# A change to a kernel

A Trainium2 kernel in raw Bass. Each change is traced through the code before it is run; then its result is given, and at the end why.

## The inputs

From the reference program:

~~~python
kernel_name = 'mk_gnn_ffn_d2_gnn_r8_52bdd5'
~~~

The reference program's inputs, by name, type and shape:

~~~text
x: float32 [6250, 256]
src: int32 [200000]
dst: int32 [200000]
edge_type_8: int32 [200000]
L0_gnn_weight: float32 [8, 256, 256]
L0_gnn_h_bias: float32 [256]
L0_gnn_loop_weight: float32 [256, 256]
L0_ffn_W_gat: float32 [256, 16]
L0_ffn_att_src: float32 [4, 4]
L0_ffn_att_dst: float32 [4, 4]
L0_ffn_b_gat: float32 [16]
L0_ffn_ln_gamma: float32 [16]
L0_ffn_ln_beta: float32 [16]
L0_ffn_W1: float32 [4, 256, 512]
L0_ffn_b1: float32 [4, 512]
L0_ffn_W2: float32 [4, 512, 256]
L0_ffn_b2: float32 [4, 256]
L0_ffn_edge_index: int32 [2, 131072]
L1_gnn_W_self: float32 [256, 256]
L1_gnn_W_neigh: float32 [256, 256]
L1_ffn_W_fx: float32 [256, 512]
L1_ffn_b_fx: float32 [512]
L1_ffn_W_x: float32 [256, 512]
L1_ffn_b_x: float32 [512]
L1_ffn_W_slice: float32 [64, 64]
L1_ffn_b_slice: float32 [64]
L1_ffn_W_q: float32 [64, 64]
L1_ffn_W_k: float32 [64, 64]
L1_ffn_W_v: float32 [64, 64]
L1_ffn_W_out: float32 [512, 256]
L1_ffn_b_out: float32 [256]
L1_ffn_temperature: float32 [1, 8, 1, 1]
~~~

## The kernel

This version passes the check below. Parts that the changes do not touch are left out, as marked.

~~~python
from contextlib import ExitStack
import concourse.bass as bass
from concourse import mybir
F32 = mybir.dt.float32
I32 = mybir.dt.int32
BF16 = mybir.dt.bfloat16
ALU = mybir.AluOpType
ACT = mybir.ActivationFunctionType
AX_X = mybir.AxisListType.X
RMAX = bass.bass_isa.ReduceOp.max
P = 128
D = 256
KH = D // P
N = 6250
NW = -(-N // P)
# ... lines 16 to 39 left out
GROUND = -(-GITEMS // P)
GSPACE = 8192
MAIN = -(-(GT * N // GSPACE + NW + 16) // TURN) * TURN
REST = GITEMS - MAIN
TRASH = NW
KEYBIT = 0x40000000
HALFW = 25
STEP = 12
PARTS = 3
DENSE = 6
DWINDOWS = (1, 2, 2, 4, 4, 4)
DSTEPS = (16, 8, 8, 8, 8, 8)
DWIDE = max(DWINDOWS)
LOGD = 14
DTILES = 1 << LOGD - 7
DGROUPS = DTILES // 2
DPARTS = (1 << LOGD) // FLAT
DLOWS = (DENSE << LOGD) // (GROUP * P)
HEADS, EXPERTS = 4, 4
HE = HEADS * EXPERTS
SRCW = HE + HEADS
DSTW = 2 * HEADS
FF = 512
NB = FF // P
ACCW = D + 1
BANK = 512
NOWHERE = 8191
# ... lines 67 to 72 stand in the diff
    body(0, 0)
    body(1, 1)
    with eng.Fori(1, NW // 2) as i:
        body(2 * i, 0)
        body(2 * i + 1, 1)
    body(NW - 1, 0)
def wait_if(eng, sem, value):
    if not isinstance(value, int) or value > 0:
        eng.wait_ge(sem, value)
class Named:
    pass
class Phase(ExitStack):
    def __init__(self, nc):
        super().__init__()
        self.nc, self.sems = nc, []
    def semaphore(self, name):
        self.sems.append(self.nc.alloc_semaphore(name))
        return self.sems[-1]
    def __exit__(self, *raised):
        out = super().__exit__(*raised)
        if raised[0] is None:
            self.nc.clear_and_free_semaphores(self.sems)
            self.nc.all_engine_barrier()
        return out
def stand(eng, sem, value, passed):
    if not isinstance(value, int) or value > 0:
        eng.wait_ge(sem, value)
        eng.sem_inc(passed, 1)
class Chain:
    def __init__(self, eng, sem):
        self.eng, self.sem, self.n = eng, sem, 0
# ... lines 104 to 108 left out
def constants(nc, b, m):
    with Phase(nc) as ctx:
        sem = lambda name: ctx.semaphore(name)
        sb = lambda name, shape, dt=F32: ctx.enter_context(nc.sbuf_tensor(name, shape, dt))
# ... lines 113 to 115 left out
        stored = sem("c_stored")
# ... lines 117 to 262 left out
def row_statistics(nc, b, use, counts=None, shifted=False):
    with Phase(nc) as ctx:
# ... lines 265 to 267 left out
        counted = ctx.semaphore(f"{use}_counted")
        combined = ctx.semaphore(f"{use}_combined")
        rooted = ctx.semaphore(f"{use}_rooted")
# ... lines 271 to 312 left out
    cut = lambda t: t[:, :].rearrange("p (a u b o c) -> p a u b o c", u=2, b=1 << (k - 1 - j), o=2, c=1 << j)
# ... lines 314 to 322 left out
    cut = lambda t: t[:, :].rearrange("p (a o c) -> p a o c", o=2, c=reach)
# ... lines 324 to 342 left out
def relation_table(nc, b, m):
# ... lines 344 to 357 left out
    with Phase(nc) as ctx:
        sem = lambda name: ctx.semaphore(name)
        sb = lambda name, shape, dt=F32: ctx.enter_context(nc.sbuf_tensor(name, shape, dt))
# ... lines 361 to 387 left out
        stored = [sem(f"r_stored{s}") for s in range(2)]
# ... lines 389 to 393 left out
        cleared = sem("r_cleared")
# ... lines 395 to 430 left out
        def _(eng):
# ... lines 432 to 437 left out
            eng.sem_inc(cleared, 1)
            for t in range(EARLY):
                if t >= RING:
                    eng.wait_ge(summed, t - RING + 1)
                    eng.sem_inc(cleared, 1)
# ... lines 443 to 445 left out
        def _(eng):
# ... lines 447 to 537 left out
            def add(g):
# ... lines 539 to 541 left out
                for side, mask in ((0, b.ewithin), (1, b.ebeyond)):
                    window = b.x[:, bass.ds(w + side, 1), :].rearrange("p a c -> p (a c)")
                    count = b.counted[:, bass.ds(w + side, 1)]
                    eng.scalar_tensor_tensor(window, sums[g % 2][:, 0:D], mask[:, g:g + 1], window,
                                             ALU.mult, ALU.add).then_inc(added, 1)
                    eng.scalar_tensor_tensor(count, sums[g % 2][:, D:ACCW], mask[:, g:g + 1], count,
# ... lines 548 to 563 left out
            for t in range(EARLY):
                if t % 2 == 0:
                    wait_if(eng, summed, t - RING + 1)
                    eng.tensor_scalar(onehot[t % RING][:, :], b.ramp[:, 0:P], b.edst[:, t:t + 1], None,
                                      ALU.is_equal).then_inc(matched[0], 1)
# ... lines 569 to 633 left out
        def _(eng):
# ... lines 635 to 649 left out
            def match(t):
                n = t // 2
                wait_if(eng, matched[1], n - 1)
                eng.activation(away[n % 2][:, :], b.ramp[:, 0:P], ACT.Abs, bias=b.edst[:, t:t + 1], scale=-1.0).then_inc(parted, 1)
                wait_if(eng, summed, t - RING + 1)
                eng.wait_ge(parted, n + 1)
                eng.activation(onehot[t % RING][:, :], away[n % 2][:, :], ACT.Relu, bias=b.ones[:, 0:1],
                               scale=-1.0).then_inc(matched[1], 1)
            for w in range(NW):
                if w % RUN >= MINE:
                    eng.activation(b.x[:, w, :], b.x[:, w, :], ACT.Identity, bias=b.shift[:, w:w + 1],
                                   scale=b.rstd[:, w:w + 1]).then_inc(normed[1], 1)
# ... lines 662 to 680 left out
def relation_sums(nc, b, m, table):
    ONEHOTS = BODY
    SUMS = 2
    SLOTS = (3, 11)
# ... lines 685 to 692 left out
    with Phase(nc) as ctx:
        sem = lambda name: ctx.semaphore(name)
        sb = lambda name, shape, dt=F32: ctx.enter_context(nc.sbuf_tensor(name, shape, dt))
# ... lines 696 to 726 left out
        laid = sem("e1_laid")
# ... lines 728 to 731 left out
        cleared = sem("e1_cleared")
# ... lines 733 to 745 left out
        stored = sem("d_stored")
# ... lines 747 to 816 left out
        def _(eng):
# ... lines 818 to 820 left out
            for t in range(TILES):
                if t >= BODY:
                    eng.wait_ge(summed, t - BODY + 1)
                    eng.sem_inc(cleared, 1)
# ... lines 825 to 827 left out
        def _(eng):
# ... lines 829 to 1007 left out
            def add(g):
# ... lines 1009 to 1014 left out
                for side, mask in ((0, b.within), (1, b.beyond)):
                    window = b.accs[:, bass.ds(w + side, 1), :].rearrange("p a c -> p (a c)")
                    eng.scalar_tensor_tensor(window, sums[g % SUMS][:, 0:ACCW], mask[:, n:n + 1], window,
                                             ALU.mult, ALU.add).then_inc(added, 1)
            def lay(c, f):
                eng.wait_ge(flipped, c * FILLS + f + 1)
                wait_if(eng, multiplied, c)
                eng.tensor_copy(turned[:, :, 2 * f * P:2 * (f + 1) * P],
                                turning[:, :].rearrange("p (k n) -> p k n", k=KH)).then_inc(laid, 1)
# ... lines 1024 to 1031 left out
            for t in range(TILES):
                wait_if(eng, summed, t - ONEHOTS + 1)
                eng.tensor_scalar(onehot[t % ONEHOTS][:, :], b.ramp[:, 0:P], b.edst[:, EARLY + t:EARLY + t + 1], None,
                                  ALU.is_equal).then_inc(matched, 1)
# ... lines 1036 to 1046 left out
                if t >= BODY and t % BODY in SLOTS:
# ... lines 1048 to 1053 left out
        def _(eng):
# ... lines 1055 to 1068 left out
            def put(c, f):
                if f < FILLS:
                    wait_if(eng, laid, c * FILLS + f)
# ... lines 1072 to 1077 left out
                if f == FILLS:
                    eng.wait_ge(laid, (c + 1) * FILLS)
# ... lines 1080 to 1103 left out
def neighbour_sums(nc, b, table):
# ... lines 1105 to 1107 left out
    AHEAD = 8
    LATER = 6
# ... lines 1110 to 1122 left out
    with Phase(nc) as ctx:
        sem = lambda name: ctx.semaphore(name)
        sb = lambda name, shape, dt=F32: ctx.enter_context(nc.sbuf_tensor(name, shape, dt))
# ... lines 1126 to 1138 left out
        cleared = sem("e2_cleared")
# ... lines 1140 to 1143 left out
        fetched = [sem(f"e2_fetched{s}") for s in range(AHEAD)]
# ... lines 1145 to 1153 left out
        def _(eng):
            for g in range(GROUPS):
# ... lines 1156 to 1158 left out
                eng.dma_start(loads[:, g % AHEAD, :], table[bass.ds(low, P), :]).then_inc(fetched[g % AHEAD], 16)
            for s in range(AHEAD):
                eng.wait_ge(fetched[s], 16 * (GROUPS // AHEAD))
        @block_ctx.scalar
        def _(eng):
            def mark(g):
                s = g % 2
                wait_if(eng, rowed, g - 1)
                for two in range(2):
                    c = column(2 * g + two)
                    eng.activation(away[s][:, two, :], b.ramp[:, 0:P], ACT.Abs, bias=b.dsrc[:, c:c + 1],
                                   scale=-1.0).then_inc(parted, 1)
                wait_if(eng, tallied, g - MARKS // 2 + 1)
                eng.wait_ge(parted, 2 * (g + 1))
                eng.activation(row[g % (MARKS // 2)][:, :, :], away[s][:, :, :], ACT.Relu, bias=b.ones[:, 0:1],
                               scale=-1.0).then_inc(rowed, 1)
# ... lines 1175 to 1186 left out
        def _(eng):
# ... lines 1188 to 1190 left out
            for t in range(TILES):
                if t >= BODY:
                    eng.wait_ge(summed, t - BODY + 1)
                    eng.sem_inc(cleared, 1)
# ... lines 1195 to 1197 left out
        def _(eng):
            a, k = Chain(eng, added), Chain(eng, taken)
            def add(g):
# ... lines 1201 to 1206 left out
                for side, mask in ((0, b.within), (1, b.beyond)):
                    window = b.accs[:, bass.ds(w + side, 1), 0:D].rearrange("p a c -> p (a c)")
                    a.did(eng.scalar_tensor_tensor(window, sums[g % 2][:, 0:D], mask[:, FROM // GROUP + g:FROM // GROUP + g + 1],
                                                   window, ALU.mult, ALU.add))
            def mark(g):
                wait_if(eng, tallied, g - MARKS // 2 + 1)
                for tile in (2 * g, 2 * g + 1):
                    eng.tensor_scalar(place[tile % MARKS][:, 0:wide(g) * P], rampw[:, 0:wide(g) * P],
                                      b.ddst[:, column(tile):column(tile) + 1], None, ALU.is_equal).then_inc(marked, 1)
# ... lines 1216 to 1226 left out
            for t in range(TILES):
                wait_if(eng, summed, t - ONEHOTS + 1)
                eng.tensor_scalar(onehot[t % ONEHOTS][:, :], b.ramp[:, 0:P], b.edst[:, FROM + t:FROM + t + 1], None,
                                  ALU.is_equal).then_inc(matched, 1)
                for g in groups_at[t]:
                    mark(g)
                    if g % DGROUPS == LATER and g > DGROUPS:
# ... lines 1234 to 1241 left out
        def _(eng):
# ... lines 1243 to 1251 left out
            def inner(g):
# ... lines 1253 to 1260 left out
                eng.wait_ge(fetched[g % AHEAD], 16 * (g // AHEAD + 1))
# ... lines 1262 to 1281 left out
def far_edges(nc, b, table, rows, use, reach, targets):
    with Phase(nc) as ctx:
        sem = lambda name: ctx.semaphore(name)
        sb = lambda name, shape, dt=F32: ctx.enter_context(nc.sbuf_tensor(name, shape, dt))
# ... lines 1286 to 1301 left out
        cleared = sem(f"{use}_cleared")
        passed = sem(f"{use}_passed")
        block = ctx.enter_context(nc.Block())
        @block.gpsimd
        def _(eng):
            far = eng.value_load(reach[0:1, 0:1], min_val=-NP, max_val=NP)
            eng.memset(got[:, D:ACCW], 1.0).then_inc(counted, 1)
            with eng.If(far > P - 1):
                eng.dma_start(edsti[:, :], targets).then_inc(brought, 16)
                with eng.Fori(0, NT) as t:
                    eng.wait_ge(indexed, t + 1)
                    eng.sem_inc(cleared, 1)
                    eng.indirect_dma_start(got[:, 0:D], None, table, bass.IndirectOffsetOnAxis(
                        ap=index[:, 0:1], axis=0)).then_inc(gathered, 16)
                eng.sem_inc(cleared, 1)
        @block.vector
        def _(eng):
            far = eng.value_load(reach[0:1, 0:1], min_val=-NP, max_val=NP)
            with eng.If(far > P - 1):
                eng.wait_ge(brought, 16)
                eng.sem_inc(added, 1)
                with eng.Fori(0, NT) as t:
# ... lines 1324 to 1330 left out
                    stand(eng, prepared, t * 2 + 2, passed)
                    with eng.Fori(0, NW) as w:
# ... lines 1333 to 1336 left out
                        eng.tensor_scalar(onehot[:, :], b.ramp[:, 0:P], shifted[:, 0:1], None,
                                          ALU.is_equal).then_inc(matched, 1)
# ... lines 1339 to 1344 left out
        def _(eng):
            far = eng.value_load(reach[0:1, 0:1], min_val=-NP, max_val=NP)
            eng.wait_ge(counted, 1)
            eng.sem_inc(cleared, 1)
            with eng.If(far > P - 1):
                eng.sem_inc(summed, 1)
                with eng.Fori(0, NT) as t:
                    eng.wait_ge(gathered, 16 * (t + 1))
                    eng.sem_inc(cleared, 1)
# ... lines 1354 to 1357 left out
                eng.sem_inc(cleared, 1)
def add_relations(nc, b, m):
    with Phase(nc) as ctx:
        bias = ctx.enter_context(nc.sbuf_tensor("a_bias", [P, D], F32))
        loaded = ctx.semaphore("a_loaded")
        done = ctx.semaphore("a_done")
        block = ctx.enter_context(nc.Block())
        @block.sync
        def _(eng):
            eng.dma_start(bias[:, :], m["h_bias"].rearrange("(a d) -> a d", a=1).broadcast_to([P, D])).then_inc(loaded, 16)
            eng.wait_ge(loaded, 16)
        @block.vector
        def _(eng):
# ... lines 1371 to 1376 left out
            v.did(eng.tensor_tensor(b.x[:, :, :], b.x[:, :, :],
                                    bias[:, :].unsqueeze(1).broadcast_to([P, NW, D]), ALU.add))
            v.settled()
def attention_inputs(nc, b, m, a):
    WAYS = 4
    AHEAD = 2
    with Phase(nc) as ctx:
        sem = lambda name: ctx.semaphore(name)
        sb = lambda name, shape, dt=F32: ctx.enter_context(nc.sbuf_tensor(name, shape, dt))
        wgat = sb("g_wgat", [P, KH, HE])
        att = sb("g_att", [P, 2, HE])
        xn = [sb(f"g_xn{s}", [P, D]) for s in range(WAYS)]
# ... lines 1389 to 1392 left out
        turned = [ctx.enter_context(nc.psum_tensor(f"g_turned{s}", [P, BANK], F32)) for s in range(WAYS)]
# ... lines 1394 to 1403 left out
        stored = sem("g_stored")
# ... lines 1405 to 1421 left out
        def _(eng):
# ... lines 1423 to 1427 left out
            for w in range(NW):
                wait_if(eng, transposed, w - WAYS + 1)
                eng.tensor_scalar(xn[w % WAYS][:, :], b.x[:, w, :], b.mean[:, w:w + 1], b.rstd[:, w:w + 1],
# ... lines 1431 to 1457 left out
        def _(eng):
            def turn(w):
                eng.wait_ge(normed, w + 1)
                wait_if(eng, copied, w - WAYS + 1)
                for k in range(KH):
                    mm = eng.transpose(turned[w % WAYS][:, k * P:(k + 1) * P], xn[w % WAYS][:, k * P:(k + 1) * P], b.ident[:, :])
# ... lines 1464 to 1478 left out
        def _(eng):
            for w in range(NW):
                eng.wait_ge(transposed, w + 1)
                eng.activation(b.xt[:, :, w * P:(w + 1) * P], turned[w % WAYS][:, 0:D].rearrange("p (k n) -> p k n", k=KH),
                               ACT.Copy).then_inc(copied, 1)
            eng.wait_ge(copied, NW)
def far_peaks(nc, b, a):
    with Phase(nc) as ctx:
        sem = lambda name: ctx.semaphore(name)
        sb = lambda name, shape, dt=F32: ctx.enter_context(nc.sbuf_tensor(name, shape, dt))
# ... lines 1489 to 1496 left out
        masked = sb("q_masked", [P, HEADS, P])
# ... lines 1498 to 1502 left out
        values = sb("q_values", [P, REST, SRCW])
# ... lines 1504 to 1512 left out
        cleared = sem("q_cleared")
        laid = sem("q_laid")
# ... lines 1515 to 1518 left out
        passed = sem("q_passed")
        raising = sem("q_raising")
        kept = sem("q_kept")
        chosen = sem("q_chosen")
        fetched = sem("q_fetched")
# ... lines 1524 to 1535 left out
        def _(eng):
# ... lines 1537 to 1540 left out
            eng.memset(values[:, :, HE:SRCW], 0.0).then_inc(numbered, 1)
            with eng.If(wide > 0):
                with eng.Fori(0, GITEMS) as t:
                    eng.wait_ge(indexed, t + 1)
                    eng.sem_inc(cleared, 1)
# ... lines 1546 to 1548 left out
                eng.sem_inc(cleared, 1)
                eng.dma_start(a.target_rows.rearrange("(w p) c -> p w c", p=P), trows[:, :, :]).then_inc(kept, 16)
                eng.wait_ge(kept, 16)
                with eng.Fori(0, REST) as t:
                    eng.wait_ge(chosen, 2 * t + 2)
                    eng.sem_inc(cleared, 1)
                    eng.indirect_dma_start(got[:, :], None, a.source_rows, bass.IndirectOffsetOnAxis(
                        ap=index[:, 0:1], axis=0)).then_inc(fetched, 16)
                    eng.indirect_dma_start(tgot[:, :], None, a.target_rows, bass.IndirectOffsetOnAxis(
                        ap=tindex[:, 0:1], axis=0)).then_inc(fetched, 16)
                eng.sem_inc(cleared, 1)
            eng.memset(top[0:1, 0:1], 0.0).then_inc(cleared, 1)
        @block.vector
        def _(eng):
            wide = eng.value_load(a.wide[0:1, 0:1], min_val=0, max_val=1)
            eng.wait_ge(numbered, 3)
            with eng.If(wide > 0):
                eng.tensor_copy(a.peak[:, :, :], a.rows[:, :, HE:SRCW]).then_inc(started, 1)
                eng.wait_ge(started, 1)
                with eng.Fori(0, GITEMS) as t:
# ... lines 1569 to 1572 left out
                    for h in range(HEADS + 1):
                        scale = got[:, HE + h:HE + h + 1] if h < HEADS else target[:, 0:1]
                        eng.tensor_scalar(diagonal[:, h, :], b.ident[:, :], scale, None,
                                          ALU.mult).then_inc(laid, 1)
# ... lines 1577 to 1579 left out
                    stand(eng, copied, 2 * (t + 1), passed)
                    with eng.Fori(0, NW) as w:
                        n = (t * NW + w) * STEPS
                        eng.tensor_scalar(match[:, :], across[:, HEADS, :], node[:, bass.ds(w, 1)], None,
                                          ALU.is_equal).then_inc(stepped, 1)
                        eng.wait_ge(stepped, n + 1)
                        eng.tensor_scalar(floor[:, :], match[:, :], 1.0, -LOWEST, ALU.subtract,
                                          ALU.mult).then_inc(stepped, 1)
                        for h in range(HEADS):
                            eng.tensor_tensor(masked[:, h, :], across[:, h, :], match[:, :],
                                              ALU.mult).then_inc(stepped, 1)
                        eng.wait_ge(stepped, n + 2 + HEADS)
                        eng.tensor_tensor(masked[:, :, :], masked[:, :, :],
# ... lines 1593 to 1595 left out
                        eng.tensor_reduce(top[:, :], masked[:, :, :], AX_X, ALU.max).then_inc(stepped, 1)
# ... lines 1597 to 1599 left out
                        stand(eng, stepped, n + 5 + HEADS, passed)
# ... lines 1601 to 1606 left out
                with eng.Fori(0, REST) as t:
                    eng.tensor_copy(index[:, :], a.esrc[:, bass.ds(t + MAIN, 1)]).then_inc(chosen, 1)
                    eng.tensor_scalar(tindex[:, :], a.edst[:, bass.ds(t + MAIN, 1)], float(NP - 1), None,
                                      ALU.min).then_inc(chosen, 1)
                    eng.wait_ge(fetched, 32 * t + 32)
                    eng.tensor_copy(values[:, bass.ds(t, 1), :].rearrange("p a c -> p (a c)"), got[:, :]).then_inc(brought, 1)
                    eng.tensor_copy(points[:, bass.ds(t, 1), :].rearrange("p a c -> p (a c)"), tgot[:, :]).then_inc(brought, 1)
                    stand(eng, brought, 2 * t + 2, passed)
                f = Chain(eng, figured)
                logit = values[:, :, HE:SRCW]
# ... lines 1617 to 1631 left out
                f.did(eng.tensor_tensor(by_head(values[:, :, 0:HE]), by_head(values[:, :, 0:HE]),
# ... lines 1633 to 1637 left out
                with eng.Fori(0, REST) as t:
                    eng.wait_ge(added, t * NW + 1)
                    eng.tensor_copy(current[:, :], values[:, bass.ds(t, 1), :].rearrange("p a c -> p (a c)")).then_inc(current_at, 1)
                    eng.tensor_copy(target[:, :], effective[:, bass.ds(t, 1)]).then_inc(current_at, 1)
                    stand(eng, current_at, 2 * t + 2, passed)
                    with eng.Fori(0, NW) as w:
# ... lines 1644 to 1646 left out
                        eng.tensor_scalar(match[:, :], b.ramp[:, 0:P], shifted[:, 0:1], None,
                                          ALU.is_equal).then_inc(placed, 1)
# ... lines 1649 to 1652 left out
                eng.tensor_copy(masked[:, 0, 0:1], top[:, 0:1]).then_inc(copied, 1)
            eng.sem_inc(ready, 1)
        @block.scalar
        def _(eng):
            eng.wait_ge(ready, 1)
            eng.activation(values[:, :, HE:SRCW], values[:, :, HE:SRCW], ACT.Exp).then_inc(powered, 1)
        @block.tensor
        def _(eng):
            wide = eng.value_load(a.wide[0:1, 0:1], min_val=0, max_val=1)
            with eng.If(wide > 0):
                with eng.Fori(0, GITEMS) as t:
                    eng.wait_ge(laid, (HEADS + 1) * (t + 1))
# ... lines 1665 to 1673 left out
                eng.sem_inc(cleared, 1)
def attention_rows(nc, b, a):
    with Phase(nc) as ctx:
        raised = ctx.enter_context(nc.sbuf_tensor("w_raised", [P, NW, HEADS], F32))
        rest = ctx.enter_context(nc.sbuf_tensor("w_rest", [P, NW, DSTW], F32))
        done = ctx.semaphore("w_done")
# ... lines 1680 to 1705 left out
def edge_items(nc, b, m, a):
    COLS = GROUND * P
    with Phase(nc) as ctx:
        sem = lambda name: ctx.semaphore(name)
        sb = lambda name, shape, dt=F32: ctx.enter_context(nc.sbuf_tensor(name, shape, dt))
# ... lines 1711 to 1716 left out
        passed = sb("i_passed", [P, GROUND, NW])
# ... lines 1718 to 1738 left out
        stored = sem("i_stored")
# ... lines 1740 to 1754 left out
        def _(eng):
# ... lines 1756 to 1767 left out
            step(eng.tensor_tensor(passed[:, :, :], item[:, :].unsqueeze(2).broadcast_to([P, GROUND, NW]),
                                   start[:, :].unsqueeze(1).broadcast_to([P, GROUND, NW]), ALU.is_ge))
            step(eng.tensor_reduce(window[:, :], passed[:, :, :], AX_X, ALU.add))
# ... lines 1771 to 1820 left out
def attention_edges(nc, b, m, a):
# ... lines 1822 to 1827 left out
    with Phase(nc) as ctx:
        sem = lambda name: ctx.semaphore(name)
        sb = lambda name, shape, dt=F32: ctx.enter_context(nc.sbuf_tensor(name, shape, dt))
# ... lines 1831 to 1852 left out
        picked = [ctx.enter_context(nc.psum_tensor(f"t_picked{s}", [P, BANK], F32)) for s in range(2)]
# ... lines 1854 to 1860 left out
        stored = [sem(f"t_stored{s}") for s in range(2)]
        indexed = sem("t_indexed")
        cleared = sem("t_cleared")
# ... lines 1864 to 1891 left out
        first_turn = lambda t, n: isinstance(t, int) and t < n
        last_turn = lambda t, n: isinstance(t, int) and t >= TURNS - n
        @block.sync
        def _(eng):
# ... lines 1896 to 1899 left out
            def store(u, w, e):
                eng.wait_ge(biased, u + 1)
                rows = a.first[e, bass.ds(w * P, PAIR), :].rearrange("(w p) d -> p w d", p=P)
                if isinstance(w, int) and w == NW - 2:
# ... lines 1904 to 1906 left out
            def body(t, s, w, e):
                if not last_turn(t, 2):
                    lay(t + 2, s)
                if isinstance(t, int) and t == UNITS:
# ... lines 1911 to 1913 left out
                elif e is not None and not first_turn(t, 1):
                    store(t - 1, 2 * (PAIRS - 2) if isinstance(w, int) else w - 2, EXPERTS - 1)
# ... lines 1916 to 1927 left out
        def _(eng):
            def body(t, s, w, e):
                eng.wait_ge(indexed, t + 1)
                eng.sem_inc(cleared, 1)
                if not first_turn(t, 2):
                    eng.wait_ge(valued, t - 1)
                    eng.sem_inc(cleared, 1)
# ... lines 1935 to 1939 left out
        def _(eng):
# ... lines 1941 to 1945 left out
            def activate(u, s, e):
                if not first_turn(u, 2):
                    eng.wait_ge(projected, u - 1)
                for g in range(2):
                    eng.wait_ge(multiplied, 2 * u + g + 1)
                    for j in (2 * g, 2 * g + 1):
                        act = eng.activation(hidden[s][:, j, :], raw[g][:, j % 2, :], ACT.Gelu, bias=b1[:, e * NB + j:e * NB + j + 1])
# ... lines 1953 to 1962 left out
        def _(eng):
            def copy(t, s):
                eng.tensor_copy(index[s][:, :], a.esrc[:, bass.ds(TURN * t, TURN)]).then_inc(indexed, 1)
            def match(t, s):
                wait_if(eng, looked, t - 1)
                eng.wait_ge(spread[s], 8 * (t - s) + 16)
                eng.tensor_scalar(pick[s][:, :, :], near[s][:, :, :], a.partition[:, 0:1], None,
                                  ALU.is_equal).then_inc(matched, 1)
            def put(t, s):
                wait_if(eng, summed, t - 1)
                for q in range(TURN):
                    eng.tensor_scalar(place[s][:, q, :], ramp[:, :], a.near[:, bass.ds(TURN * t + q, 1)], None,
                                      ALU.is_equal).then_inc(placed, 1)
            def lift(t, s):
                n = LIFTS * t
                part = lambda c: picked[s][:, 0:TURN * WIDTH].rearrange("p (t c d) -> p t c d", t=TURN, c=PARTS)[:, :, c, :]
# ... lines 1979 to 2010 left out
            def bias(u, s, e):
# ... lines 2012 to 2016 left out
            def body(t, s, w, e):
# ... lines 2018 to 2023 left out
                if e is not None and not first_turn(t, 1) or isinstance(t, int) and t == UNITS:
                    bias(t - 1, 1 - s, e - 1 if e else EXPERTS - 1)
# ... lines 2026 to 2039 left out
        def _(eng):
# ... lines 2041 to 2046 left out
            def look(t, s, column):
                eng.wait_ge(matched, t + 1)
                if not isinstance(t, int) or t >= 2:
                    eng.wait_ge(lifted, LIFTS * t - 2 * LIFTS + 3)
                for q in range(TURN):
                    mm = eng.matmul(picked[s][:, q * WIDTH:(q + 1) * WIDTH], pick[s][:, q, :],
# ... lines 2053 to 2062 left out
            def hide(u, w, e):
                for g in range(2):
                    if not first_turn(u, 1):
                        eng.wait_ge(activated, 2 * u - 1 + g)
                    for j in (2 * g, 2 * g + 1):
                        for k in range(KH):
                            mm = eng.matmul(raw[g][:, j % 2, :], w1[:, e, k, j * P:(j + 1) * P],
                                            b.xt[:, k, bass.ds(w * P, PAIR)], start=(k == 0), stop=(k == KH - 1))
                    mm.then_inc(multiplied, 1)
# ... lines 2072 to 2080 left out
            def body(t, s, w, e):
                if e is not None:
                    hide(t, w, e)
                if not last_turn(t, 1):
                    look(t + 1, 1 - s, columns(t + 1))
                if e is not None and not first_turn(t, 1) or isinstance(t, int) and t == UNITS:
# ... lines 2087 to 2097 left out
def gates(nc, b, m, a):
    with Phase(nc) as ctx:
        sb = lambda name, shape, dt=F32: ctx.enter_context(nc.sbuf_tensor(name, shape, dt))
        sem = lambda name: ctx.semaphore(name)
# ... lines 2102 to 2129 left out
        def _(eng):
# ... lines 2131 to 2164 left out
            step(eng.tensor_tensor(mixed[:, :, :], mixed[:, :, :], wide(stat[:, 3, :]), ALU.mult))
            step(eng.tensor_tensor(mixed[:, :, :], mixed[:, :, :], param(1), ALU.mult))
            step(eng.tensor_tensor(mixed[:, :, :], mixed[:, :, :], param(2), ALU.add))
            step(eng.tensor_reduce(score[:, :, :], mixed[:, :, :].rearrange("p w (h e) -> p w e h", e=EXPERTS),
                                   AX_X, ALU.add))
            step(eng.tensor_scalar(score[:, :, :], score[:, :, :], 1.0 / HEADS, None, ALU.mult))
            n = 0
            for i in range(EXPERTS):
                for j in range(EXPERTS):
                    if i != j:
                        v.did(eng.tensor_tensor(beaten[:, n, :], score[:, :, j], score[:, :, i],
                                                ALU.is_ge if j < i else ALU.is_gt))
                        n += 1
            v.did(eng.tensor_reduce(stat[:, 0, :], score[:, :, :], AX_X, ALU.max))
            v.settled()
            step(eng.tensor_reduce(rank[:, :, :].rearrange("p w e -> p e w"),
                                   beaten[:, :, :].rearrange("p (i j) w -> p i w j", i=EXPERTS), AX_X, ALU.add))
            eng.tensor_tensor(score[:, :, :], score[:, :, :],
                              stat[:, 0, :].unsqueeze(2).broadcast_to([P, NW, EXPERTS]),
                              ALU.subtract).then_inc(asked, 1)
            eng.wait_ge(weighed, 3)
            step(eng.scalar_tensor_tensor(score[:, :, :], rank[:, :, :], 1.5, score[:, :, :], ALU.is_lt, ALU.mult))
            step(eng.tensor_reduce(stat[:, 0, :], score[:, :, :], AX_X, ALU.add))
            step(eng.reciprocal(stat[:, 1, :], stat[:, 0, :]))
            step(eng.tensor_tensor(a.gate[:, :, :], score[:, :, :],
                                   stat[:, 1, :].unsqueeze(2).broadcast_to([P, NW, EXPERTS]), ALU.mult))
# ... lines 2191 to 2196 stand in the diff
        mixed = [ctx.enter_context(nc.psum_tensor(f"m_mixed{s}", [P, BANK], F32)) for s in range(BANKS)]
# ... lines 2198 to 2203 stand in the diff
        first = a.first.rearrange("e (w p) d -> w p e d", p=P)
        @block.sync
# ... lines 2206 to 2211 stand in the diff
        @block.scalar
# ... lines 2213 to 2219 stand in the diff
        def _(eng):
# ... lines 2221 to 2238 stand in the diff
            count(NW - 1)
            eng.wait_ge(counted, NW)
def sparse_table(nc, b, m):
# ... lines 2242 to 2247 stand in the diff
        with eng.Fori(1, NW // WAYS) as i:
            body([(WAYS * i + q, q) for q in range(WAYS)])
        body([(NW - 1, 0)])
    with Phase(nc) as ctx:
        sem = lambda name: ctx.semaphore(name)
        sb = lambda name, shape, dt=F32: ctx.enter_context(nc.sbuf_tensor(name, shape, dt))
        weights = sb("n_weights", [P, KH, 2, D])
        xn = [sb(f"n_xn{s}", [P, D]) for s in range(2)]
        xt = [sb(f"n_xt{s}", [P, KH, P]) for s in range(2)]
# ... lines 2257 to 2263 stand in the diff
        normed = sem("n_normed")
        transposed = sem("n_transposed")
        copied = sem("n_copied")
        multiplied = sem("n_multiplied")
        evacuated = sem("n_evacuated")
        brought = sem("n_brought")
# ... lines 2270 to 2275 stand in the diff
        stored = [sem(f"n_stored{s}") for s in range(WAYS)]
        block = ctx.enter_context(nc.Block())
        table = m["table2"].rearrange("(w p) d -> w p d", p=P)
        @block.sync
        def _(eng):
            for n, source in enumerate((m["W_self"], m["W_neigh"])):
                eng.dma_start(weights[:, :, n, :], source.rearrange("(k p) d -> p k d", p=P)).then_inc(loaded, 16)
            eng.dma_start(b.esrc[:, :], m["src_cols"]).then_inc(brought, 16)
            eng.dma_start(b.edst[:, :], m["scr_edst"]).then_inc(brought, 16)
            eng.dma_start(b.dsrc[:, :], m["scr_dsrc"]).then_inc(brought, 16)
            eng.dma_start(b.ddst[:, :], m["scr_ddst"]).then_inc(brought, 16)
            eng.dma_start(b.dfirst[:, :], m["scr_dfirst"].rearrange("(a g) -> a g", a=1)).then_inc(brought, 16)
            eng.dma_start(b.dwindow[:, :], m["scr_dwindow"].rearrange("(a g) -> a g", a=1)).then_inc(brought, 16)
            eng.dma_start(b.failed[:, :], m["scr_failed"]).then_inc(brought, 16)
            def body(few):
                for w, q in few:
                    eng.wait_ge(chosen, w + 1)
                    eng.dma_start(table[w], sparse[q][:, :]).then_inc(stored[q], 16)
            each_few(eng, body)
            for q in range(WAYS):
                eng.wait_ge(stored[q], 16 * (NW // WAYS + (q == 0)))
            eng.wait_ge(loaded, 32)
# ... lines 2298 to 2308 stand in the diff
            def search(few):
                earlier = lambda w, q: (w - q) * (2 * ROUNDS // WAYS)
                for r in range(ROUNDS):
                    values = lambda q: full[q][:, 1, :] if r == 0 else left[q][:, :]
                    for w, q in few:
                        if r == 0:
                            eng.wait_ge(evacuated, w + 1)
                        stand(eng, picked[q], earlier(w, q) + 2 * r, passed)
# ... lines 2317 to 2329 stand in the diff
                search(here(0))
                search(here(GROUP4))
            pair(0)
            with eng.Fori(1, NW // WAYS) as i:
                pair(i)
            search([(NW - 1, 0)])
            eng.wait_ge(brought, 112)
            eng.tensor_scalar(b.edst[:, 0:DENSE * DTILES], b.edst[:, 0:DENSE * DTILES], 0.0, b.failed[:, 0:1],
                              ALU.mult, ALU.subtract).then_inc(checked, 1)
# ... lines 2339 to 2345 stand in the diff
                eng.wait_ge(normed, w + 1)
                wait_if(eng, copied, w - 1)
                eng.transpose(turned[s][:, 0:P], xn[s][:, 0:P], b.ident[:, :])
                eng.transpose(turned[s][:, P:D], xn[s][:, P:D], b.ident[:, :]).then_inc(transposed, 1)
            def body(w, s):
                if not (isinstance(w, int) and w == NW - 1):
                    turn(w + 1, 1 - s)
                eng.wait_ge(copied, w + 1)
                wait_if(eng, evacuated, w - 1)
                for k in range(KH):
                    mm = eng.matmul(product[s][:, :], xt[s][:, k, :],
                                    weights[:, k, :, :].rearrange("p n d -> p (n d)"),
                                    start=(k == 0), stop=(k == KH - 1))
                mm.then_inc(multiplied, 1)
            eng.wait_ge(loaded, 32)
            turn(0, 0)
            each_window(eng, body)
        @block.scalar
        def _(eng):
            def norm(w):
                wait_if(eng, transposed, w - 1)
                eng.activation(xn[w % 2][:, :], b.x[:, w, :], ACT.Identity, bias=b.shift[:, w:w + 1],
                               scale=b.rstd[:, w:w + 1]).then_inc(normed, 1)
            def copy(w):
                eng.wait_ge(transposed, w + 1)
# ... lines 2371 to 2376 stand in the diff
            for w in range(NW):
                if w + 2 < NW:
# ... lines 2379 to 2389 stand in the diff
        done = ctx.semaphore("d_done")
        block = ctx.enter_context(nc.Block())
        @block.vector
        def _(eng):
            v = Chain(eng, done)
            v.did(eng.reciprocal(share[:, :], b.degree[:, :]))
            v.settled()
            v.did(eng.tensor_tensor(b.acc[:, :, 0:D], b.acc[:, :, 0:D],
                                    share[:, :].unsqueeze(2).broadcast_to([P, NW, D]), ALU.mult))
            v.settled()
            v.did(eng.tensor_tensor(b.x[:, :, :], b.x[:, :, :], b.acc[:, :, 0:D], ALU.add))
            v.settled()
def attention_phase(nc, b, m):
    with Phase(nc) as ctx:
        sb = lambda name, shape, dt=F32: ctx.enter_context(nc.sbuf_tensor(name, shape, dt))
        a = Named()
        a.rows = sb("rows", [P, NW, SRCW])
        a.drows = sb("drows", [P, NW, DSTW])
        a.peak = sb("peak", [P, NW, HEADS])
        a.gate = sb("gate", [P, NW, EXPERTS])
        a.wide = sb("wide", [1, 1], I32)
        a.over = sb("over", [1, 1])
        a.first = nc.dram_tensor("first_outputs", [EXPERTS, NP, D], F32).ap()
        a.source_rows = nc.dram_tensor("source_rows", [NP, SRCW], F32).ap()
        a.target_rows = nc.dram_tensor("target_rows", [NP, DSTW], F32).ap()
        a.near_rows = nc.dram_tensor("near_rows", [GROUND * P, P], BF16).ap()
        with ExitStack() as edges:
# ... lines 2417 to 2423 left out
            with nc.sbuf_tensor("edst_items", [P, GROUND * P], F32) as a.edst:
# ... lines 2425 to 2433 left out
def slice_weights(nc, b, m, f):
    with Phase(nc) as ctx:
        sem = lambda name: ctx.semaphore(name)
        sb = lambda name, shape: ctx.enter_context(nc.sbuf_tensor(name, shape, F32))
# ... lines 2438 to 2444 left out
        bias = ctx.enter_context(nc.psum_tensor("l_bias", [P, BANK], F32))
# ... lines 2446 to 2464 left out
        def _(eng):
# ... lines 2466 to 2476 left out
            v.did(eng.tensor_tensor(f.blogit[:, :].rearrange("p (h g) -> p h g", h=SH),
                                    bias[:, :].rearrange("p (h g) -> p h g", h=SH),
# ... lines 2479 to 2481 left out
        def _(eng):
            eng.wait_ge(loaded, 192)
            for h in range(SH):
# ... lines 2485 to 2487 left out
                eng.matmul(bias[:, h * SG:(h + 1) * SG], bx[:, h:h + 1].broadcast_to([SD, P]), wslice[:, :], start=True, stop=False)
                mm = eng.matmul(bias[:, h * SG:(h + 1) * SG], b.ones[0:1, :], bslice[:, :], start=False, stop=True)
            mm.then_inc(multiplied, 1)
def slice_tokens(nc, b, f):
    XNS = 4
    with Phase(nc) as ctx:
        sem = lambda name: ctx.semaphore(name)
        sb = lambda name, shape: ctx.enter_context(nc.sbuf_tensor(name, shape, F32))
# ... lines 2496 to 2615 left out
def slice_attention(nc, b, f):
    with Phase(nc) as ctx:
        sem = lambda name: ctx.semaphore(name)
        sb = lambda name, shape: ctx.enter_context(nc.sbuf_tensor(name, shape, F32))
# ... lines 2620 to 2691 left out
        def _(eng):
            eng.wait_ge(ve, f.steps[4])
            eng.activation(att[:, :], att[:, :], ACT.Exp, scale=float(SD) ** -0.5).then_inc(ac, 1)
# ... lines 2695 to 2734 left out
def slice_output(nc, b, m, f):
    with Phase(nc) as ctx:
        sem = lambda name: ctx.semaphore(name)
# ... lines 2738 to 2742 left out
        stored = sem("o_stored")
# ... lines 2744 to 2767 left out
        def _(eng):
            def body(w, s):
                eng.wait_ge(added, w + 1)
                if isinstance(w, int) and w == NW - 1:
# ... lines 2772 to 2778 left out
        sb = lambda name, shape: ctx.enter_context(nc.sbuf_tensor(name, shape, F32))
# ... lines 2780 to 2796 left out
def build(nc, m):
# ... lines 2798 to 2815 left out
    with ExitStack() as ctx:
        sb = lambda name, shape, dt=F32: ctx.enter_context(nc.sbuf_tensor(name, shape, dt))
# ... lines 2818 to 2828 left out
        with ExitStack() as inner:
# ... lines 2830 to 2842 left out
            with Phase(nc) as first:
# ... lines 2844 to 2854 left out
                b.weighted = first.semaphore("weighted")
# ... lines 2856 to 2881 left out
def laid_out(i, np):
    pad = NT * P - E
    columns = lambda a: np.ascontiguousarray(a.reshape(-1, P).T)
    rows = lambda a, fill: np.concatenate([a, np.full(pad, fill, a.dtype)])
# ... lines 2886 to 2918 left out
~~~

## The check

Each version is built for the chip and then run in the instruction-level simulator with its race detector on. The run must end, and the outputs must be finite and agree with the reference within bounds. A version can fail by a data race, a semaphore race, a deadlock, NaN or inf, wrong values, a read of memory that it has not written, or a refusal by the build. The simulator fills memory that was never written with NaN and refuses most reads of bytes that still belong to an earlier tile. The race detector takes semaphore waits and drains, with what follows from them, as order. Queue order serves between TensorE's matmuls and transposes, except in the row-tile case below; on another engine it does not order a compute instruction's write after an earlier compute instruction's read, whatever the distance. It also counts as data races, when nothing orders them, two engines on one PSUM bank and 32-partition quadrant, reads included; two matmuls from different row tiles of one tiling mode into one bank and quadrant; and two Pool instructions in which different Q7 cores both read or both write the same 16 partitions, the cores being counted from each operand's start partition. A wait on an engine's compute instruction covers its earlier compute instructions. Most reads of SBUF or PSUM bytes last written under another tensor's name are refused, padding included.

## Change 1, to the kernel above

~~~diff
--- before.py
+++ after.py
@@ -67,6 +67,7 @@
 EPS = 1e-5
 SPREAD = 16.0
 LOWEST = -3.0e38
+TAKEN = -2.0 ** 127
 SH, SD, SG = 8, 64, 64
 INNER = SH * SD
 def each_window(eng, body):
@@ -2191,6 +2192,7 @@
 def blend(nc, b, a):
     SLOTS = 6
     BANKS = 4
+    TURNED = EXPERTS - 1
     with Phase(nc) as ctx:
         outputs = [ctx.enter_context(nc.sbuf_tensor(f"m_outputs{s}", [P, EXPERTS, D], F32)) for s in range(SLOTS)]
         gates = [ctx.enter_context(nc.sbuf_tensor(f"m_gates{s}", [P, EXPERTS, P], F32)) for s in range(BANKS)]
@@ -2198,6 +2200,7 @@
         fetched = [ctx.semaphore(f"m_fetched{s}") for s in range(SLOTS)]
         laid = ctx.semaphore("m_laid")
         summed = ctx.semaphore("m_summed")
+        gated = ctx.semaphore("m_gated")
         blended = ctx.semaphore("m_blended")
         counted = ctx.semaphore("m_counted")
         block = ctx.enter_context(nc.Block())
@@ -2206,6 +2209,7 @@
         def _(eng):
             for w in range(NW):
                 wait_if(eng, summed, w - SLOTS + 1)
+                wait_if(eng, gated, w - SLOTS + 1)
                 eng.dma_start(outputs[w % SLOTS][:, :, :], first[w]).then_inc(fetched[w % SLOTS], 16)
             for s in range(SLOTS):
                 eng.wait_ge(fetched[s], 16 * len(range(s, NW, SLOTS)))
@@ -2213,7 +2217,7 @@
         def _(eng):
             for w in range(NW):
                 wait_if(eng, summed, w - BANKS + 1)
-                for e in range(EXPERTS):
+                for e in range(TURNED):
                     eng.activation(gates[w % BANKS][:, e, :], b.ident[:, :], ACT.Copy,
                                    scale=a.gate[:, w, e:e + 1]).then_inc(laid, 1)
         @block.tensor
@@ -2221,18 +2225,26 @@
             for w in range(NW):
                 wait_if(eng, blended, w - BANKS + 1)
                 eng.wait_ge(fetched[w % SLOTS], 16 * (w // SLOTS + 1))
-                for e in range(EXPERTS):
-                    eng.wait_ge(laid, EXPERTS * w + e + 1)
+                for e in range(TURNED):
+                    eng.wait_ge(laid, TURNED * w + e + 1)
                     mm = eng.matmul(mixed[w % BANKS][:, 0:D], gates[w % BANKS][:, e, :], outputs[w % SLOTS][:, e, :],
-                                    start=(e == 0), stop=(e == EXPERTS - 1))
+                                    start=(e == 0), stop=(e == TURNED - 1))
                 mm.then_inc(summed, 1)
         @block.vector
         def _(eng):
+            def gate(w):
+                eng.wait_ge(fetched[w % SLOTS], 16 * (w // SLOTS + 1))
+                eng.scalar_tensor_tensor(b.x[:, w, :], outputs[w % SLOTS][:, TURNED, :], a.gate[:, w, TURNED:EXPERTS],
+                                         b.x[:, w, :], ALU.mult, ALU.add).then_inc(gated, 1)
             def count(w):
                 eng.wait_ge(blended, w + 1)
                 eng.bn_stats(b.counts[:, w, :], b.x[:, w, :]).then_inc(counted, 1)
+            gate(0)
             for w in range(NW):
+                if w + 1 < NW:
+                    gate(w + 1)
                 eng.wait_ge(summed, w + 1)
+                eng.wait_ge(gated, w + 1)
                 eng.tensor_tensor(b.x[:, w, :], b.x[:, w, :], mixed[w % BANKS][:, 0:D], ALU.add).then_inc(blended, 1)
                 if w > 0:
                     count(w - 1)
@@ -2242,6 +2254,7 @@
     ROUNDS = 32 // 8
     GROUP4 = 4
     WAYS = 2 * GROUP4
+    LATER = WAYS - 1
     assert NW % WAYS == 1 and ROUNDS == GROUP4
     def each_few(eng, body):
         body([(q, q) for q in range(WAYS)])
@@ -2257,7 +2270,9 @@
         full = [sb(f"n_full{s}", [P, 2, D]) for s in range(WAYS)]
         left = [sb(f"n_left{s}", [P, D]) for s in range(WAYS)]
         best = [sb(f"n_best{s}", [P, 8]) for s in range(WAYS)]
+        mask = [sb(f"n_mask{s}", [P, D]) for s in range(WAYS)]
         sparse = [sb(f"n_sparse{s}", [P, D]) for s in range(WAYS)]
+        less = sb("n_less", [P, 1])
         turned = [ctx.enter_context(nc.psum_tensor(f"n_turned{s}", [P, BANK], F32)) for s in range(2)]
         product = [ctx.enter_context(nc.psum_tensor(f"n_product{s}", [P, BANK], F32)) for s in range(2)]
         loaded = sem("n_loaded")
@@ -2270,6 +2285,8 @@
         checked = sem("n_checked")
         picked = [sem(f"n_picked{s}") for s in range(WAYS)]
         passed = sem("n_passed")
+        searched = sem("n_searched")
+        masked = sem("n_masked")
         chosen = sem("n_chosen")
         added = sem("n_added")
         cleared = sem("n_cleared")
@@ -2298,11 +2315,21 @@
             eng.wait_ge(brought, 112)
         @block.gpsimd
         def _(eng):
+            def choose(w):
+                eng.wait_ge(masked, w + 1)
+                wait_if(eng, stored[w % WAYS], 16 * (w // WAYS))
+                eng.tensor_tensor(sparse[w % WAYS][:, :], mask[w % WAYS][:, :], full[w % WAYS][:, 1, :], ALU.mult).then_inc(chosen, 1)
+            eng.memset(less[:, :], -1.0).then_inc(cleared, 1)
             eng.memset(b.accs[:, :, :], 0.0).then_inc(cleared, 1)
             for w in range(NW):
                 eng.wait_ge(evacuated, w + 1)
                 eng.tensor_tensor(b.x[:, w, :], b.x[:, w, :], full[w % WAYS][:, 0, :], ALU.add).then_inc(added, 1)
-            eng.wait_ge(cleared, 1)
+                if w >= LATER:
+                    choose(w - LATER)
+            for w in range(NW - LATER, NW):
+                choose(w)
+            eng.wait_ge(cleared, 2)
+            eng.wait_ge(chosen, NW)
             eng.wait_ge(added, NW)
         @block.vector
         def _(eng):
@@ -2317,13 +2344,12 @@
                         eng.max(best[q][:, :], values(q)).then_inc(picked[q], 1)
                     for w, q in few:
                         stand(eng, picked[q], earlier(w, q) + 2 * r + 1, passed)
-                        eng.match_replace(left[q][:, :], best[q][:, :], values(q), LOWEST).then_inc(picked[q], 1)
+                        if r == 0 and (not isinstance(w, int) or w >= WAYS):
+                            stand(eng, masked, w - WAYS + 1, passed)
+                        eng.match_replace(left[q][:, :], best[q][:, :], values(q), TAKEN).then_inc(picked[q], 1)
                 for w, q in few:
                     eng.wait_ge(picked[q], earlier(w, q) + 2 * ROUNDS)
-                    if not isinstance(w, int) or w >= WAYS:
-                        eng.wait_ge(stored[q], (w - q) * (16 // WAYS))
-                    eng.scalar_tensor_tensor(sparse[q][:, :], left[q][:, :], LOWEST, full[q][:, 1, :],
-                                             ALU.is_equal, ALU.mult).then_inc(chosen, 1)
+                    eng.sem_inc(searched, 1)
             def pair(i):
                 here = lambda low: [(WAYS * i + q, q % WAYS) for q in range(low, low + GROUP4)
                                     if not isinstance(i, int) or WAYS * i + q < NW]
@@ -2339,7 +2365,6 @@
             eng.scalar_tensor_tensor(b.farspan[:, :], b.failed[0:1, 0:1], float(P), b.maxspan[:, :],
                                      ALU.mult, ALU.max).then_inc(checked, 1)
             eng.wait_ge(checked, 2)
-            eng.wait_ge(chosen, NW)
         @block.tensor
         def _(eng):
             def turn(w, s):
@@ -2371,6 +2396,12 @@
                 wait_if(eng, multiplied, w - 1)
                 eng.activation(xt[w % 2][:, :, :].rearrange("p k n -> p (k n)"), turned[w % 2][:, 0:D],
                                ACT.Copy).then_inc(copied, 1)
+            def hide(w):
+                eng.wait_ge(searched, w + 1)
+                wait_if(eng, chosen, w - WAYS + 1)
+                eng.activation(mask[w % WAYS][:, :], left[w % WAYS][:, :], ACT.Relu, bias=less[:, 0:1],
+                               scale=-2.0 ** -126).then_inc(masked, 1)
+            eng.wait_ge(cleared, 1)
             norm(0)
             norm(1)
             copy(0)
@@ -2379,11 +2410,15 @@
                     norm(w + 2)
                 if w + 1 < NW:
                     copy(w + 1)
+                if w >= LATER:
+                    hide(w - LATER)
                 eng.wait_ge(multiplied, w + 1)
                 wait_if(eng, chosen, w - WAYS + 1)
                 wait_if(eng, added, w - WAYS + 1)
                 eng.activation(full[w % WAYS][:, :, :].rearrange("p n d -> p (n d)"), product[w % 2][:, :],
                                ACT.Copy).then_inc(evacuated, 1)
+            for w in range(NW - LATER, NW):
+                hide(w)
 def add_neighbours(nc, b):
     with Phase(nc) as ctx:
         share = ctx.enter_context(nc.sbuf_tensor("d_share", [P, NW], F32))
~~~

### Trace

Step 1. The diff in order.
- `TAKEN = -2.0 ** 127` is a new constant.
- `blend`: `TURNED` = 3 and semaphore `m_gated`. Sync gains a wait on `gated`. Scalar and tensor loops cover three experts, and the `laid` counts are scaled to match. Vector gains `gate(w)`, which writes `b.x[:, w, :]`.
- `sparse_table`: `LATER` = 7, `mask` (8 x 1 KiB), `less` (4 bytes), semaphores `searched` and `masked`.
- Pool gains `choose` and a memset of `less`; `cleared` now reaches 2.
- Vector replaces with `TAKEN`, waits on `masked`, increments `searched`, and loses the write to `sparse` and the wait on `chosen`.
- Scalar gains `hide`, which writes `mask`.

Step 2. Blend, output slots. NW = 49. Can the DMA for w = 6 overwrite slot 0 while Vector still reads expert 3? Sync waits `summed` >= 1 and `gated` >= 1, so both the matmuls and `gate(0)` are complete. At w = 48 both waits are for 43, covering w = 42, the previous tile in slot 0. Vector waits `fetched[0]` >= 16 for w = 0, and the next increment of that semaphore comes only after `gate(0)`. No partial DMA count can satisfy either reader's wait. `summed` and `gated` guard the slot together.

Step 3. Blend, `laid` and PSUM. Scalar gives three increments per w; tensor waits 3w + e + 1: 1, 2, 3 at w = 0 and 145 to 147 at w = 48, the total being 147. `start` falls on e = 0 and `stop` on e = 2. Expert 3 of `gates` is neither written nor read. The bank is reused after `blended` >= w - 3, meaning the add of w - 4 is complete. Scalar reuses `gates` after `summed` >= w - 3. The counts agree.

Step 4. Blend, order on `b.x`. Vector issues gate(0), gate(1), waits `summed` >= 1 and `gated` >= 1, then adds the bank into window 0. `gated` >= 1 covers gate(0), while gate(1) touches window 1. At w = 48 no further gate is issued and `gated` >= 49 is required. `count(w - 1)` waits `blended` >= w. The gate's scalar `a.gate[:, w, 3:4]` is [P, 1] in SBUF; both tensor inputs are in SBUF and the whole-tensor slices begin together. In-place use is elementwise. The result is x + g3*o3 + the three others, the old sum in another order. For progress, gate(w+1) needs DMA w+1, which needs `summed` and `gated` at w - 4, already reached.

Step 5. Arithmetic of the mask. Is a replaced entry turned into exactly 1? `-2.0 ** 127` is -(2^127) and `-2.0 ** -126` is -(2^-126), the smallest normal. Their product is 2, plus bias -1 gives 1, and Relu gives 1. The Trainium skill's ScalarE page gives the affine as one fp32 fused step. A kept value v of ordinary size gives -1 with a negligible term, so Relu gives 0; even if the tiny product were flushed, -1 remains. Later rounds of `max` see -2^127 below every real value, so 32 entries are still selected. `mask * full` equals the old `is_equal` product except for the sign of zero.

Step 6. `less`. Pool memsets it first and increments `cleared`; scalar waits `cleared` >= 1 before everything. The second increment belongs to the later `accs` memset on the same engine, whose completion follows. Pool finally waits for 2. The write of `less` is therefore before its first read.

Step 7. `left`. Who may read it when `match_replace` of w = 8 overwrites slot 0? `hide(0)` on scalar. Vector stands on `masked` >= 1 at r = 0, exactly hide(0). For w = 48, `masked` >= 41 covers hide(40). Within dynamic iterations w is 8i + q and the same expression holds. In the other direction, `hide(w)` waits `searched` >= w + 1. Increments follow `wait_ge(picked[q], earlier + 8)`: at w = 0 that is 8, at w = 8 it is 16, at w = 48 it is 56. The groups run 0-3, 4-7, 8-11 and so on, so `searched` counts in window order. The `sem_inc` is a sequencer instruction, but the wait before it establishes completion.

Step 8. `mask`, `sparse`, `full`. `hide(w)` waits `chosen` >= w - 7, so choose(w - 8) has read the mask slot. `choose(w)` waits `masked` >= w + 1 and `stored[w % 8]` >= 16*(w // 8). For w = 8 that is 16; for w = 48 it is 96, with six earlier DMAs from w = 0, 8, ..., 40. The next DMA on that semaphore needs this very choose. Its read of `full` follows the Pool wait `evacuated` >= w + 8, or 49 in the tail. Scalar overwrites `full` for w + 8 after `chosen` >= w + 1; through `masked`, `searched` and `picked` this also covers Vector's reads. `added` covers Pool's half 0.

Step 9. Pool coverage and legality. The main loop chooses 0 at w = 7 through 41 at w = 48; the tail chooses 42 to 48. Operands are full SBUF tiles in fp32 starting at partition 0, so each core serves its own partitions. Nothing is in PSUM. The shared port with Vector costs time only.

Step 10. Is there a cycle? Scalar at w = 7 runs hide(0), needing search group 0-3, which needs `evacuated` >= 4; seven are done. It then evacuates 7. At w = 8, hide(1) is ready, and the evacuation needs `chosen` >= 1: Pool at w = 7 has `evacuated` >= 8 and `masked` >= 1. At w = 11, hide(4) needs group 4-7, evacuated by then; evacuation 11 needs choose(3), run by Pool at w = 10 after hide(3).

Group 8-11 needs `evacuated` 12 and `masked` up to 4, both present after w = 11. At w = 15, hide(8) needs this group. In general hide(w - 7) needs evacuations through at most w - 4 and masks through at most w - 12. None lies ahead on scalar.

Tail: hide(42) needs `chosen` >= 35 and hide(48) needs 41, choose(40), made by Pool at w = 47. The final search needs `masked` >= 41, made by hide(40) at scalar w = 47. All 49 finish.

Step 11. Removed waits and clearing. Vector no longer waits `chosen` or `stored`; Pool takes the `stored` wait and waits `chosen` >= 49. Pool's choose(48) observes all 49 masks, scalar observes all 49 `searched`, and sync waits for all stores. Nothing is pending at the clear.

Step 12. Space. Growth is 8 KiB and 4 bytes per partition in `sparse_table`. The resident tensors are in left-out lines, so the total cannot be formed.

Step 13. No fault was found. The riskiest new access is Vector's overwrite of `left` under scalar's read, closed by `stand(eng, masked, w - WAYS + 1, passed)`. Remaining doubt lies in SBUF space and in the extreme constants. The forecast is that the version passes.

Verdict before the run: it passes the check (chance of passing: 88 in 100).

### Result

The version passed the check. It also gave the right result on a Trainium2 chip.

## Why change 1 passed

A near version deadlocked:

~~~text
DeadlockException: Deadlock detected!
simulate(): machine quiescent with 17 timeline(s) still parked — deadlock:
  core 0 I-37045: parked on SemWait { wait: SyncWait { sync_type: semaphore, id: 119, ant_name: Some("n_chosen"), wait_mode: sem_ge_imm, wait_value: Some(1), wait_reg: None }, receive_overhead_ns: 0 }
  core 0 I-37166: parked on SemWait { wait: SyncWait { sync_type: semaphore, id: 105, ant_name: Some("n_evacuated"), wait_mode: sem_ge_imm, wait_value: Some(9), wait_reg: None }, receive_overhead_ns: 35 }
[cut]
~~~

From that version to this one:

~~~diff
--- before.py
+++ after.py
@@ -2255,5 +2255,5 @@
     GROUP4 = 4
     WAYS = 2 * GROUP4
-    LATER = WAYS
+    LATER = WAYS - 1
     assert NW % WAYS == 1 and ROUNDS == GROUP4
     def each_few(eng, body):
@@ -2346,5 +2346,5 @@
                         stand(eng, picked[q], earlier(w, q) + 2 * r + 1, passed)
                         if r == 0 and (not isinstance(w, int) or w >= WAYS):
-                            eng.wait_ge(masked, w - WAYS + 1)
+                            stand(eng, masked, w - WAYS + 1, passed)
                         eng.match_replace(left[q][:, :], best[q][:, :], values(q), TAKEN).then_inc(picked[q], 1)
                 for w, q in few:
~~~

The easiest place to break was the delayed handoff among scalar, Vector and Pool. Before evacuating w = 8, scalar waits `wait_if(eng, chosen, w - WAYS + 1)`, which is `chosen` >= 1. Pool runs `choose(w - LATER)` only after `eng.wait_ge(evacuated, w + 1)`.

With `LATER = WAYS - 1`, that is 7, Pool makes choose(0) at w = 7, after `evacuated` >= 8. Scalar has by then evacuated 0 to 7 and issued hide(0), so slot 0, which w = 8 fills next, is freed in time.

The near version had `LATER = WAYS`, that is 8. choose(0) then came at Pool's w = 8, behind `evacuated` >= 9, while the ninth evacuation waited for `chosen` >= 1. The message names `n_chosen` with value 1 and `n_evacuated` with value 9. The other parked timelines are cut or likely followers.

The rule comes from the code: an in-order queue must not put the release of a slot behind a wait for that slot's next fill. The second hunk, `eng.wait_ge(masked, ...)` to `stand(...)`, keeps the same wait value and adds an increment of `passed`; it does not touch this cycle. The near version with only that hunk applied was not run.

The trace in hindsight. The forecast was right. Step 10 decided it: at w = 8 the evacuation needs `chosen` >= 1, and Pool supplies it at w = 7 with `evacuated` >= 8. Its general bound, evacuations through w - 4 and masks through w - 12, recounts correctly, as does the tail (hide(48) needs choose(40)). Step 13 named the overwrite of `left` as riskiest, while the near version broke on the cycle that step 10 closes. Step 12 left the SBUF total open because of left-out lines; the pass settles that the build fits, and the chip result settles the constants of step 5 for the tested input.

To carry over. When a slot's release is delayed by some number of trips on an in-order engine, compare that delay with the ring depth: work out which fill the releasing engine awaits first, and check that this fill does not itself wait for the release.
